# A change to a kernel

A Trainium2 kernel in raw Bass. Each change is traced through the code before it is run; then its result is given, and at the end why.

## The inputs

The reference program's inputs, by name, type and shape:

~~~text
x: float32 [6250, 256]
src: int32 [100000]
dst: int32 [100000]
edge_weight: float32 [100000]
L0_gnn_W: float32 [256, 256]
L0_ffn_gate_w: float32 [256, 16]
L0_ffn_gate_b: float32 [16]
L0_ffn_w1: float32 [16, 256, 512]
L0_ffn_b1: float32 [16, 512]
L0_ffn_w2: float32 [16, 512, 256]
L0_ffn_b2: float32 [16, 256]
L0_ffn_gamma: float32 [256]
L0_ffn_beta: float32 [256]
~~~

## The kernel

This version passes the check below. Parts that the changes do not touch are left out, as marked.

~~~python
import concourse.bass as bass
from concourse import mybir
from contextlib import ExitStack
# ... lines 4 to 12 stand in the diff
        self.base, self.per, self.turn, self.n = self.base + turns * self.per, 0, 0, 0
    def __call__(self, instruction):
        instruction.then_inc(self.done, 1)
        self.n += 1
        self.engine.wait_ge(self.done, self.turn * self.per + (self.base + self.n))
def await_turn(engine, sem, turn, per, value):
    if isinstance(turn, int):
        if per * turn + value > 0:
            engine.wait_ge(sem, per * turn + value)
    else:
        engine.wait_ge(sem, turn * per + value)
def gnn_moe_kernel(nc, x, src, dst, edge_weight, gnn_w, gate_w, gate_b, w1, b1, w2, b2, gamma, beta, out):
    fp32, bf16, i32, u32 = mybir.dt.float32, mybir.dt.bfloat16, mybir.dt.int32, mybir.dt.uint32
    ALU, ACT, AX = mybir.AluOpType, mybir.ActivationFunctionType, mybir.AxisListType
    ds = bass.ds
    P = 128
    N, D = x.shape
    NE = src.shape[0]
    EX, _, F = w1.shape
    EPS = 1e-5
    NB = D // P
    NW = -(-N // P)
    WB = 7
    WT = NW // WB
    assert WB * WT == NW
    NP = NW * P
    LASTW = N - (NW - 1) * P
    GT = 8
    GE = GT * P
    NG = -(-NE // GE)
# ... lines 43 to 45 left out
    COPIES = 4
    JUNK = NP
    ROWS = NP + P
    GB = 2
# ... lines 50 to 53 left out
    FB = F // P
# ... lines 55 to 62 left out
    acc = [nc.dram_tensor(f"acc{c}", [ROWS, D], fp32).ap() for c in range(COPIES)]
    ctx = ExitStack()
    with ctx:
        def sb(name, shape, dt):
            return ctx.enter_context(nc.sbuf_tensor(name, shape, dt))
        def bank(name, shape, dt=fp32):
            return ctx.enter_context(nc.psum_tensor(name, shape, dt))
        def sem(name):
            return ctx.enter_context(nc.semaphore(name))
        zeros = sb("zeros", [P, 10 * D], fp32)
        ones = sb("ones", [P, P], fp32)
        ident = sb("ident", [P, P], fp32)
# ... lines 75 to 79 left out
        before = sb("before", [P, P], fp32)
        eps = sb("eps", [P, 1], fp32)
        x1 = sb("x1", [P, NW, D], fp32)
# ... lines 83 to 102 left out
        w1_sb = sb("w1_sb", [P, 2, NB, F], fp32)
        w2_sb = sb("w2_sb", [P, 2, FB, D], fp32)
# ... lines 105 to 110 left out
        def sb(name, shape, dt):
            return layer1.enter_context(nc.sbuf_tensor(name, shape, dt))
# ... lines 113 to 118 left out
        def sb(name, shape, dt):
            return prepare.enter_context(nc.sbuf_tensor(name, shape, dt))
# ... lines 121 to 140 left out
        bk = [bank(f"bank{i}", [P, 512]) for i in range(8)]
# ... lines 142 to 158 left out
        later_in = sem("later_in")
        b1_in = sem("b1_in")
        b1_turned = sem("b1_turned")
        w_t = sem("w_t")
        wT_ready = sem("wT_ready")
        mv_ready = sem("mv_ready")
        std_ready = sem("std_ready")
        shift_ready = sem("shift_ready")
        xn_ready = sem("xn_ready")
        xn_turned = sem("xn_turned")
        xnT_ready = sem("xnT_ready")
        h_done = sem("h_done")
        h_copied = sem("h_copied")
        h_stored = sem("h_stored")
        src_stored = sem("src_stored")
        table_ready = sem("table_ready")
        table_stored = sem("table_stored")
        table_back = sem("table_back")
        floats_ready = sem("floats_ready")
        cols_turned = sem("cols_turned")
        cols_taken = sem("cols_taken")
        src_b_in = [sem(f"src_b_in{q}") for q in range(GB)]
        h_in = [sem(f"h_in{q}") for q in range(GB)]
        gathered = sem("gathered")
        rows_ready = sem("rows_ready")
        dst_ready = sem("dst_ready")
        pick_ready = sem("pick_ready")
        mixed = sem("mixed")
        mix_ready = sem("mix_ready")
# ... lines 188 to 193 stand in the diff
                body(t)
        RING = 4
        A = ROWS // P
        ZA = zeros.shape[1] // D
        def earlier(j):
            return j - RING + 1 if j >= RING else (j + RING if j + RING < WB else j) - WB + 1
        with nc.Block() as block:
            @block.sync
            def _(sp):
                sp.wait_ge(pads_set, 3)
                for rows, given in ((src_rows, src), (dst_rows, dst), (wgt_rows, edge_weight)):
                    sp.dma_start(rows[0:FULL, :], given[0:FULL * GE].rearrange("(g e) -> g e", e=GE)).then_inc(edges_in, 16)
                    sp.dma_start(rows[FULL:FULL + 1, 0:REST], given[FULL * GE:NE].rearrange("(g e) -> g e", g=1)).then_inc(edges_in, 16)
                sp.dma_start(w_rows[:], gnn_w.rearrange("(b p) d -> p b d", p=P)).then_inc(w_in, 16)
                sp.dma_start(b1_rows[:], b1.rearrange("e (b p) -> (e b) p", p=P)).then_inc(b1_in, 16)
                for t in range(WT - 1):
                    sp.dma_start(x1[:, t * WB:(t + 1) * WB, :],
                                 x[t * WB * P:(t + 1) * WB * P, :].rearrange("(w p) d -> p w d", p=P)).then_inc(x_in, 16)
                sp.wait_ge(pads_set, 4)
                w0 = (WT - 1) * WB
                sp.dma_start(x1[:, w0:NW - 1, :],
                             x[w0 * P:(NW - 1) * P, :].rearrange("(w p) d -> p w d", p=P)).then_inc(x_in, 16)
                sp.dma_start(x1[0:LASTW, NW - 1, :], x[(NW - 1) * P:N, :]).then_inc(x_in, 16)
                sp.wait_ge(edges_in, 96)
                sp.dma_start(src_dram, src_rows[:]).then_inc(src_stored, 16)
                sp.wait_ge(table_ready, 1)
                sp.dma_start(table_dram, table[:]).then_inc(table_stored, 16)
                sp.wait_ge(table_stored, 16)
                sp.dma_start(table_b[:], table_dram.partition_broadcast(P)).then_inc(table_back, 16)
                sp.dma_start(acc[0][0:(NW - 1) * P, :].rearrange("(p a) d -> p (a d)", p=P),
                             x[0:(NW - 1) * P, :].rearrange("(p a) d -> p (a d)", p=P)).then_inc(acc_init, 16)
                sp.dma_start(acc[0][(NW - 1) * P:N, :], x[(NW - 1) * P:N, :]).then_inc(acc_init, 16)
                sp.wait_ge(zero_set, 1)
                sp.dma_start(acc[0][N:NP, :], zeros[0:NP - N, 0:D]).then_inc(acc_init, 16)
                sp.dma_start(acc[0][NP:ROWS, :], zeros[:, 0:D]).then_inc(acc_init, 16)
                for c in range(1, COPIES):
                    rows = acc[c].rearrange("(p a) d -> p (a d)", p=P)
# ... lines 231 to 233 left out
                for to, given in ((gate_bb, gate_b), (b2_b, b2), (gamma_b, gamma), (beta_b, beta)):
                    sp.dma_start(to[:], given.partition_broadcast(P)).then_inc(later_in, 16)
                def body(t):
                    sp.wait_ge(h_copied, t * WB + WB)
                    sp.dma_start(h_rows_dram[ds(t * (WB * P), WB * P), :].rearrange("(w p) d -> p w d", p=P),
                                 x1[:, ds(t * WB, WB), :]).then_inc(h_stored, 16)
# ... lines 240 to 243 left out
                sp.wait_ge(acc_init, 16 * (4 + (COPIES - 1) * A // ZA))
            @block.gpsimd
            def _(pool):
# ... lines 247 to 250 left out
                pool.memset(x1[:, NW - 1, :], 0.0).then_inc(pads_set, 1)
                link(pool.memset(ident[:], 0.0))
                pool.affine_select(out=ident[:], in_=ident[:], compare_op=ALU.not_equal, fill=1.0, base=0,
                                   pattern=[[-1, P]], channel_multiplier=1).then_inc(consts, 1)
                link(pool.memset(ones[:], 1.0))
                pool.affine_select(out=before[:], in_=ones[:], compare_op=ALU.is_gt, fill=0.0, base=0,
                                   pattern=[[-1, P]], channel_multiplier=1).then_inc(consts, 1)
                pool.memset(ones_b[:], 1.0).then_inc(consts, 1)
                pool.affine_select(out=upper_f[:], in_=ones[:], compare_op=ALU.is_gt, fill=0.0, base=0,
                                   pattern=[[1, P]], channel_multiplier=-1).then_inc(consts, 1)
                pool.iota(iota_i[:], [[1, P]], base=0, channel_multiplier=0).then_inc(consts, 1)
                pool.iota(part_i[:], [[0, 1]], base=0, channel_multiplier=1).then_inc(consts, 1)
# ... lines 263 to 265 left out
            def _(act):
                def copy_h(t, j):
                    act.wait_ge(h_done, t * WB + (j + 1))
                    act.sem_inc(act_steps, 1)
                    act.activation(x1[:, ds(t * WB + j, 1), :].rearrange("p w d -> p (w d)"), bk[4 + j % RING][:, 0:D],
# ... lines 271 to 274 left out
                def body(t):
                    for j in range(WB):
                        await_turn(act, xn_turned, t, WB, j + 1 - WB)
                        act.activation(xn[:, j, :], x1[:, ds(t * WB + j, 1), :].rearrange("p w d -> p (w d)"), ACT.Identity,
# ... lines 279 to 281 left out
                        elif not isinstance(t, int):
# ... lines 283 to 287 left out
            def _(dve):
# ... lines 289 to 304 left out
                for n, field in enumerate((DST, SRC, WGT)):
                    for half in range(2):
                        dve.wait_ge(cols_turned, 2 * n + half + 1)
                        v.tensor_copy(cols[:, :, field, 4 * half:4 * half + 4],
                                      bk[6 + half][:, 0:4 * NG].rearrange("p (j g) -> p g j", j=4)).then_inc(cols_taken, 1)
                for b in range(NB):
                    dve.wait_ge(w_t, b + 1)
                    v.tensor_copy(wT[:, b, :], bk[b][:, 0:D]).then_inc(wT_ready, 1)
                dve.wait_ge(b1_turned, 1)
                v.tensor_copy(b1_cols[:], bk[2][:, 0:EX * FB]).then_inc(b1_taken, 1)
                dve.wait_ge(x_in, 16 * (WT + 1))
                with dve.Fori(0, WT) as t:
                    for j in range(WB):
                        s = v.bn_stats(stats[:, ds(t * WB + j, 1), :].rearrange("p w s -> p (w s)"),
                                       x1[:, ds(t * WB + j, 1), :].rearrange("p w d -> p (w d)"))
# ... lines 320 to 327 left out
                def body(t):
                    for j in range(WB):
                        dve.wait_ge(xn_turned, t * WB + (j + 1))
                        await_turn(dve, h_done, t, WB, j + 1 - WB)
                        v.tensor_copy(xnT[:, j, :, :], bk[j % RING][:, 0:D].rearrange("p (b n) -> p b n", b=NB)).then_inc(xnT_ready, 1)
# ... lines 333 to 349 left out
            def _(pe):
                pe.wait_ge(consts, 7)
                for n, rows in enumerate((dst_rf, src_rf, wgt_rows)):
                    pe.wait_ge(floats_ready, min(n + 1, 2))
                    for half in range(2):
                        if n > 0:
                            pe.wait_ge(cols_taken, 2 * n + half - 1)
                        for j in range(4):
                            e = (4 * half + j) * P
                            s = nc.tensor.transpose(bk[6 + half][:, j * NG:(j + 1) * NG], rows[:, e:e + P], ident[0:NG, 0:NG])
                        s.then_inc(cols_turned, 1)
                pe.wait_ge(w_in, 16)
                for b in range(NB):
                    for a in range(NB):
                        s = nc.tensor.transpose(bk[b][:, a * P:(a + 1) * P], w_rows[:, a, b * P:(b + 1) * P], ident[:])
                    s.then_inc(w_t, 1)
                pe.wait_ge(b1_in, 16)
                nc.tensor.transpose(bk[2][:, 0:EX * FB], b1_rows[:], ident[0:EX * FB, 0:EX * FB]).then_inc(b1_turned, 1)
# ... lines 368 to 370 left out
                def product(t, j):
                    pe.wait_ge(xnT_ready, t * WB + (j + 1))
                    await_turn(pe, h_copied, t, WB, earlier(j))
                    for b in range(NB):
                        s = nc.tensor.matmul(bk[4 + j % RING][:, 0:D], xnT[:, j, b, :], wT[:, b, :],
                                             start=b == 0, stop=b == NB - 1)
                    s.then_inc(h_done, 1)
                def body(t):
                    for j in range(WB):
                        pe.wait_ge(xn_ready, t * WB + (j + 1))
                        await_turn(pe, xnT_ready, t, WB, earlier(j))
                        for b in range(NB):
                            s = nc.tensor.transpose(bk[j % RING][:, b * P:(b + 1) * P], xn[:, j, b * P:(b + 1) * P], ident[:])
                        s.then_inc(xn_turned, 1)
                        if j > 0:
                            product(t, j - 1)
                        elif not isinstance(t, int):
                            product(t - 1, WB - 1)
                turn_loop(pe, body)
                product(WT - 1, WB - 1)
        prepare.close()
        def sb(name, shape, dt):
            return layer1.enter_context(nc.sbuf_tensor(name, shape, dt))
        cols_s = sb("cols_s", [P, GB, 5, GT], fp32)
        src_b = sb("src_b", [P, GB, GE], i32)
        h_buf = sb("h_buf", [P, GB, GT, D], fp32)
        dup = sb("dup", [P, GB, GT], fp32)
        row_f = sb("row_f", [P, GB, GT], fp32)
        row_i = sb("row_i", [P, GB, GT], i32)
        dst_i = sb("dst_i", [P, GB, GT], i32)
        merge = sb("merge", [P, GB, GT, P], fp32)
        pick = sb("pick", [P, GB, GT, P], fp32)
        mix = sb("mix", [P, 2, 2, P], fp32)
        msg = sb("msg", [P, 4, 2, D], fp32)
        def turns(engine, body):
# ... lines 406 to 411 stand in the diff
                def body(i):
                    for q in range(GB):
                        await_turn(sp, pick_ready, i, GB * GT, GT * (q + 1) - GB * GT)
                        sp.dma_start(src_b[:, q, :], src_dram[ds(i * GB + q, 1), :].to_broadcast([P, GE])).then_inc(src_b_in[q], 16)
                        slow = sp.value_load(table_i[0:1, ds(i * (2 * GB) + (2 * q + 1), 1)], min_val=0, max_val=1)
                        lo = sp.value_load(table_i[0:1, ds(i * (2 * GB) + 2 * q, 1)], min_val=0, max_val=NP - P)
                        await_turn(sp, summed, i, PT, PAIRS * (q + 1) - PT)
                        sp.sem_inc(sp_steps, 1)
# ... lines 420 to 425 stand in the diff
                def settled():
                    pool.sem_inc(pool_steps, 1)
                def body(i):
                    for q in range(GB):
                        pool.wait_ge(dst_ready, i * GB + (q + 1))
                        slow = pool.value_load(table_i[0:1, ds(i * (2 * GB) + (2 * q + 1), 1)], min_val=0, max_val=1)
                        with pool.If(slow == 1):
                            await_turn(pool, summed, i, PT, PAIRS * (q + 1) - PT)
                            settled()
                            for j in range(GT):
                                pool.indirect_dma_start(h_buf[:, q, j, :], None, h_rows_dram,
                                                        bass.IndirectOffsetOnAxis(ap=dst_i[:, q, j:j + 1], axis=0)).then_inc(gathered, 16)
                            pool.wait_ge(gathered, pool.value_load(gathers_i[0:1, ds(i * GB + q, 1)], min_val=16 * GT, max_val=16 * GT * NG))
                            pool.sem_inc(h_in[q], 16)
                        pool.wait_ge(rows_ready, i * GB + (q + 1))
                        for j in range(GT):
                            u = q * GT + j
                            c = u % COPIES
                            if j % 2 == 0:
                                pool.wait_ge(msg_ready, i * PT + (u // 2 + 1))
                            per = 16 * GB * GT // COPIES
                            await_turn(pool, added[c], i, per, 16 * (u // COPIES))
                            settled()
                            pool.indirect_dma_start(acc[c], bass.IndirectOffsetOnAxis(ap=row_i[:, q, j:j + 1], axis=0),
                                                    msg[:, (u // 2) % 4, j % 2, :], None,
                                                    compute_op=ALU.add).then_inc(added[c], 16)
                turns(pool, body)
                for c in range(COPIES):
                    pool.wait_ge(added[c], 16 * NG * GT // COPIES)
            @block.vector
            def _(dve):
                link = Chain(dve, dve_step)
                v = nc.vector
                def body(i):
                    link.enter(i, 3 * GB)
                    for q in range(GB):
                        link(v.tensor_copy(cols_s[:, q, :, :], cols[:, ds(i * GB + q, 1), :, :].rearrange("p g f j -> p (g f) j")))
                        await_turn(dve, summed, i, PT, PAIRS * (q + 1) - PT)
                        v.tensor_copy(dst_i[:, q, :], cols_s[:, q, DST, :]).then_inc(dst_ready, 1)
                        await_turn(dve, mixed, i, PT, PAIRS * (q + 1) - PT)
# ... lines 466 to 476 left out
                        for c in range(COPIES):
                            per = 16 * GB * GT // COPIES
                            await_turn(dve, added[c], i, per, 16 * GT // COPIES * (q + 1) - per)
# ... lines 480 to 482 left out
            def _(pe):
                def sums(i, k, slow):
# ... lines 485 to 488 left out
                    await_turn(pe, msg_ready, i, PT, k + 1 - 4)
                    for e in range(2):
                        j = (2 * k + e) % GT
                        s = nc.tensor.matmul(bk[2 + k % 4][:, e * D:(e + 1) * D], mix[:, k % 2, e, :],
                                             h_buf[:, q, ds(slow * j, 1), :].rearrange("p j d -> p (j d)"), start=True, stop=True)
                    s.then_inc(summed, 1)
                def body(i):
                    prev = i - 1
                    slow = None
                    for k in range(PT):
                        q = k // PAIRS
                        pe.wait_ge(pick_ready, i * (GB * GT) + (2 * k + 2))
                        await_turn(pe, mix_ready, i, PT, k + 1 - 2)
                        for e in range(2):
                            j = (2 * k + e) % GT
                            s = nc.tensor.matmul(bk[k % 2][:, e * P:(e + 1) * P], pick[:, q, j, :], merge[:, q, j, :], start=True, stop=True)
                        s.then_inc(mixed, 1)
                        if k == 0:
                            if isinstance(i, int):
# ... lines 508 to 517 left out
                sums(GTURNS - 1, PT - 1, sl)
            @block.scalar
            def _(act):
                def take_msg(i, k):
                    act.wait_ge(summed, i * PT + (k + 1))
                    for c in ((2 * k) % COPIES, (2 * k + 1) % COPIES):
                        per = 16 * GB * GT // COPIES
                        await_turn(act, added[c], i, per, 16 * ((2 * k - 8) // COPIES + 1))
                    act.activation(msg[:, k % 4, :, :], bk[2 + k % 4][:, 0:2 * D].rearrange("p (e d) -> p e d", e=2),
                                   ACT.Copy).then_inc(msg_ready, 1)
                def body(i):
                    for k in range(PT):
                        act.wait_ge(mixed, i * PT + (k + 1))
                        await_turn(act, summed, i, PT, k + 1 - 2)
                        act.activation(mix[:, k % 2, :, :], bk[k % 2][:, 0:2 * P].rearrange("p (e m) -> p e m", e=2),
                                       ACT.Copy).then_inc(mix_ready, 1)
                        if k > 0:
                            take_msg(i, k - 1)
                        elif not isinstance(i, int):
                            take_msg(i - 1, PT - 1)
                turns(act, body)
                take_msg(GTURNS - 1, PT - 1)
        layer1.close()
        def window_turns(engine, body):
            body(0, 0, 2)
            with engine.Fori(0, (WT - 3) // 2) as i:
                body(i * 2 + 1, 1, 2)
                body(i * 2 + 2, 0, 2)
            body(WT - 2, 1, 1)
            body(WT - 1, 0, 0)
# ... lines 548 to 556 stand in the diff
        rs = sb("rs", [P, WB], fp32)
        sh = sb("sh", [P, WB], fp32)
        xr = [sb(f"xr{q}", [P, WB, RW], fp32) for q in range(2)]
        xrT = sb("xrT", [P, 2, NB, P], fp32)
        logits = sb("logits", [P, WB, EX], fp32)
        top8 = sb("top8", [P, WB, 8], fp32)
        idx8 = sb("idx8", [P, WB, 8], u32)
        choice = sb("choice", [P, WB, 2], fp32)
        hot_f = sb("hot_f", [P, K2, EX], fp32)
        hot = sb("hot", [P, K2, EX], bf16)
        hot_sum = sb("hot_sum", [P, EX], fp32)
        ranks = sb("ranks", [P, K2, EX], fp32)
        slot_f = sb("slot_f", [P, K2], fp32)
        slot_i = sb("slot_i", [P, 2, K2], i32)
# ... lines 571 to 577 stand in the diff
        mv2_ready = sem("mv2_ready")
        std2_ready = sem("std2_ready")
        norm2_ready = sem("norm2_ready")
        xr_ready = sem("xr_ready")
        xr_turned = sem("xr_turned")
        xrT_ready = sem("xrT_ready")
        gated = sem("gated")
        logits_taken = sem("logits_taken")
        hot_ready = sem("hot_ready")
        ranked = sem("ranked")
        slots_ready = sem("slots_ready")
        sent = [sem(f"sent{q}") for q in range(2)]
        gate_own = sem("gate_own")
        counted = sem("counted")
        counts_ready = sem("counts_ready")
        tiles_ready = sem("tiles_ready")
        fill_set = sem("fill_set")
# ... lines 595 to 610 stand in the diff
                with sp.Fori(0, EX // 2) as i:
                    for q in range(2):
                        e = i * 2 + q
                        count = sp.value_load(counts_i[0:1, ds(e, 1)], min_val=0, max_val=NP)
                        sp.dma_start(slots_dram[ds(e * CAP + count, P), :], filler[:, q, :]).then_inc(filled, 16)
                sp.wait_ge(filled, 16 * EX)
            @block.gpsimd
            def _(pool):
                def body(t, q, more):
                    pool.wait_ge(slots_ready, t + 1)
                    pool.sem_inc(pool_steps, 1)
                    for n in range(K2):
                        pool.indirect_dma_start(slots_dram, bass.IndirectOffsetOnAxis(ap=slot_i[:, q, n:n + 1], axis=0),
                                                xr[q][:, n // 2, :], None).then_inc(sent[q], 16)
                window_turns(pool, body)
                pool.wait_ge(sent[0], 16 * K2 * ((WT + 1) // 2))
# ... lines 627 to 634 stand in the diff
                    if q == 0:
                        await_turn(act, sent[0], t, 8 * K2, 0)
                    else:
                        await_turn(act, sent[1], t, 8 * K2, -8 * K2)
                    act.wait_ge(norm2_ready, t + 1)
                    for j in range(WB):
                        act.activation(xr[q][:, j, 0:D], x1[:, ds(t * WB + j, 1), :].rearrange("p w d -> p (w d)"),
                                       ACT.Identity, bias=sh[:, j:j + 1], scale=rs[:, j:j + 1]).then_inc(xr_ready, 1)
                    for j in range(WB):
                        act.wait_ge(xr_turned, t * WB + (j + 1))
                        await_turn(act, gated, t, WB, j - 1)
                        act.activation(xrT[:, j % 2, :, :], bk[j % 2][:, 0:D].rearrange("p (b n) -> p b n", b=NB),
                                       ACT.Copy).then_inc(xrT_ready, 1)
                window_turns(act, body)
                act.wait_ge(gap_ready, 1)
                act.activation(ratio[:], gap[:], ACT.Exp).then_inc(ratio_ready, 1)
            @block.tensor
            def _(pe):
                def turn_window(t, q, j):
                    pe.wait_ge(xr_ready, t * WB + (j + 1))
                    await_turn(pe, xrT_ready, t, WB, j - 1)
# ... lines 656 to 662 stand in the diff
                        await_turn(pe, x1_ready, t, 1, 0)
# ... lines 664 to 670 stand in the diff
                    await_turn(pe, logits_taken, t, 1, 0)
                    turn_window(t, q, 0)
                    for j in range(WB):
                        if j + 1 < WB:
                            turn_window(t, q, j + 1)
                        pe.wait_ge(xrT_ready, t * WB + (j + 1))
                        for b in range(NB):
# ... lines 678 to 685 stand in the diff
                    for n in range(1, K2):
                        nc.tensor.matmul(bk[3][:, n * EX:K2 * EX], ones_b[:], hot[:, 0:K2 - n, :].rearrange("p n e -> p (n e)"),
                                         start=False, stop=False, skip_group_check=True)
                    nc.tensor.matmul(bk[3][:, 0:K2 * EX].rearrange("p (n e) -> p n e", e=EX), ones_b[:],
# ... lines 690 to 698 stand in the diff
            @block.vector
            def _(dve):
                link = Chain(dve, gate_own)
                v = nc.vector
                def sum_and_measure(t):
                    dve.wait_ge(x1_in[0], t * 16 + 16)
                    for j in range(0, WB, 2):
                        n = min(2, WB - j)
                        dve.wait_ge(parts_summed, t * WB + (j + n))
                        here = x1[:, ds(t * WB + j, n), :]
                        s = v.tensor_tensor(here, here, bk[4 + j // 2][:, 0:n * D].rearrange("p (w d) -> p w d", d=D), ALU.add)
                    link(s)
                    dve.sem_inc(x1_ready, 1)
                    for j in range(WB):
                        s = v.bn_stats(stats2[:, j, :], x1[:, ds(t * WB + j, 1), :].rearrange("p w d -> p (w d)"))
                    link(s)
                    dve.sem_inc(dve_steps, 1)
                    for j in range(WB):
                        s = v.bn_aggr(mv2[:, j, :], stats2[:, j, :])
                    s.then_inc(mv2_ready, 1)
                def norm_factors(t):
                    dve.wait_ge(std2_ready, t + 1)
                    await_turn(dve, xr_ready, t, WB, 0)
                    link(v.reciprocal(rs[:], std2[:]))
                    link(v.scalar_tensor_tensor(sh[:], mv2[:, :, 0], -1.0, rs[:], ALU.mult, ALU.mult))
# ... lines 724 to 731 stand in the diff
                    s = v.tensor_tensor(logits[:], bk[2][:, 0:WB * EX].rearrange("p (w e) -> p w e", e=EX),
                                        gate_bb[:, None, :].to_broadcast([P, WB, EX]), ALU.add)
                    link(s)
                    dve.sem_inc(logits_taken, 1)
                    for j in range(WB):
                        s = v.max(top8[:, j, :], logits[:, j, :])
                    link(s)
                    dve.sem_inc(dve_steps, 1)
                    for j in range(WB):
                        s = v.max_index(idx8[:, j, :], top8[:, j, :], logits[:, j, :])
                    link(s)
                    v.tensor_copy(top2[:, ds(t * WB, WB), :], top8[:, :, 0:2])
                    link(v.tensor_copy(choice[:], idx8[:, :, 0:2]))
                    for k in range(2):
                        s = v.tensor_tensor(hot_f[:].rearrange("p (w k) e -> p w k e", k=2)[:, :, k, :],
                                            iota_f[:, None, 0:EX].to_broadcast([P, WB, EX]),
                                            choice[:, :, k:k + 1].to_broadcast([P, WB, EX]), ALU.is_equal)
                    link(s)
                    v.tensor_reduce(hot_sum[:], hot_f[:].rearrange("p n e -> p e n"), AX.X, ALU.add)
                    link(v.tensor_copy(hot[:], hot_f[:]))
                    dve.sem_inc(hot_ready, 1)
                    dve.wait_ge(ranked, t + 1)
                    link(v.tensor_tensor(ranks[:], bk[3][:, 0:K2 * EX].rearrange("p (n e) -> p n e", e=EX),
                                         expert_base[:, None, :].to_broadcast([P, K2, EX]), ALU.add))
                    link(v.tensor_tensor(ranks[:], ranks[:], hot_f[:], ALU.mult))
                    v.tensor_tensor(carry_f[:], carry_f[:], hot_sum[:], ALU.add)
                    link(v.tensor_reduce(slot_f[:], ranks[:], AX.X, ALU.add))
                    v.tensor_copy(carry[:], carry_f[:])
                    v.tensor_copy(xr[q][:, :, TOKEN], tok[:])
                    v.tensor_copy(xr[q][:, :, CHOICE], choice[:, :, 0])
# ... lines 762 to 767 stand in the diff
                        sum_and_measure(t + 2)
                for q in range(2):
                    v.memset(xr[q][:, :, D:RW], 0.0)
                v.memset(carry_f[:], 0.0)
                v.memset(carry[:], 0.0)
                link(v.memset(filler[:], 0.0))
                for j in range(WB):
                    v.tensor_scalar(tok[:, j:j + 1], part_f[:], float(j * P), None, ALU.add)
                v.tensor_scalar(expert_base[:], iota_f[:, 0:EX], float(CAP), None, ALU.mult)
                for q in range(2):
                    v.tensor_scalar(filler[:, q, TOKEN:TOKEN + 1], part_f[:], float(NP + q * P), None, ALU.add)
# ... lines 779 to 785 stand in the diff
                link(v.tensor_copy(counts_f[:], bk[0][0:1, 0:EX]))
                v.tensor_copy(counts_i[:], counts_f[:]).then_inc(counts_ready, 1)
                link(v.tensor_scalar(ntiles_i[:], counts_f[:], float(P - 1), None, ALU.add))
                link(v.tensor_scalar(ntiles_i[:], ntiles_i[:], P.bit_length() - 1, None, ALU.arith_shift_right))
                link(v.tensor_scalar(ntiles_f[:], ntiles_i[:], 1.0, None, ALU.max))
                link(v.tensor_tensor_scan(ends_f[:], ones[0:1, 0:EX], ntiles_f[:], 0.0, ALU.mult, ALU.add))
                v.memset(tiles_i[:, 0:1], 0)
                link(v.tensor_copy(tiles_i[:, 1:EX + 1], ends_f[:]))
                v.tensor_tensor(gap[:], top2[:, :, 1], top2[:, :, 0], ALU.subtract).then_inc(gap_ready, 1)
                dve.wait_ge(ratio_ready, 1)
                link(v.tensor_scalar(total[:], ratio[:], 1.0, None, ALU.add))
                link(v.reciprocal(first_w[:], total[:]))
                link(v.tensor_tensor(second_w[:], ratio[:], first_w[:], ALU.mult))
        gate_stage.close()
        xn2 = ctx.enter_context(nc.sbuf_tensor("xn2", [P, NW, D], fp32))
        expert_stage = ctx.enter_context(ExitStack())
        def sb(name, shape, dt):
            return expert_stage.enter_context(nc.sbuf_tensor(name, shape, dt))
        xt = sb("xt", [P, RW], fp32)
        xtT = sb("xtT", [P, NB, P], fp32)
        held = sb("held", [P, 2], fp32)
        other = sb("other", [P, 1], fp32)
        to_i = sb("to_i", [P, 2, 1], i32)
        start_i = sb("start_i", [P, 3], i32)
        hT = sb("hT", [P, FB, P], fp32)
        y_sb = sb("y_sb", [P, 2, D], fp32)
        xt_in = sem("xt_in")
        xt_turned = sem("xt_turned")
        xt_read = sem("xt_read")
        xtT_ready = sem("xtT_ready")
# ... lines 816 to 823 left out
        def experts(engine, start, tile, end):
            with engine.Fori(0, EX // 2) as i:
                for q in range(2):
                    e = i * 2 + q
                    lo = engine.value_load(tiles_i[0:1, ds(e, 1)], min_val=0, max_val=MAXT)
                    hi = engine.value_load(tiles_i[0:1, ds(e + 1, 1)], min_val=1, max_val=MAXT)
                    start(i, e, q)
                    with engine.Fori(lo, hi) as s:
# ... lines 832 to 835 left out
        def nothing(*_):
            pass
        with nc.Block() as block:
            @block.sync
            def _(sp):
# ... lines 841 to 854 left out
            def _(pool):
# ... lines 856 to 876 left out
            def _(act):
                act.sem_inc(hT_ready, 1)
                def norm_input(w):
                    act.activation(xn2[:, ds(w, 1), :].rearrange("p w d -> p (w d)"), x1[:, ds(w, 1), :].rearrange("p w d -> p (w d)"),
                                   ACT.Identity, bias=shift2[:, ds(w, 1)], scale=rstd2[:, ds(w, 1)]).then_inc(xn2_ready, 1)
                def start(i, e, q):
                    for n in range(WE):
                        norm_input(e * WE + n)
                def tile(i, e, q, s, lo):
                    act.wait_ge(down_done, s + 1)
                    for f in range(FB):
                        act.wait_ge(up_done, s * FB + (f + 1))
                        act.activation(hT[:, f, :], bk[f][:, 0:P], ACT.Relu,
                                       bias=b1_cols[:, ds(e * FB + f, 1)]).then_inc(hT_ready, 1)
                def end(i, e, q, hi):
                    act.wait_ge(down_done, hi + 1)
                    act.sem_inc(sp_steps, 1)
                    with act.If(i < EX // 2 - 1):
                        load_expert(act, (e + 2).with_bounds(min_val=2, max_val=EX - 1), q)
                    act.nop()
                experts(act, start, tile, end)
                for n in range(WE * EX, NW):
                    norm_input(n)
            @block.tensor
            def _(pe):
                def turn_tile():
                    for b in range(NB):
                        s = nc.tensor.transpose(bk[4][:, b * P:(b + 1) * P], xt[:, b * P:(b + 1) * P], ident[:])
                    s.then_inc(xt_turned, 1)
                pe.sem_inc(down_done, 1)
                pe.sem_inc(xt_turned, 1)
# ... lines 908 to 914 stand in the diff
                    pe.wait_ge(hT_ready, s * FB + 1)
                    for f in range(FB):
                        for b in range(NB):
                            m = nc.tensor.matmul(bk[f][:, 0:P], w1_sb[:, q, b, f * P:(f + 1) * P], xtT[:, b, :],
                                                 start=b == 0, stop=b == NB - 1)
                        m.then_inc(up_done, 1)
                    pe.wait_ge(xt_in, s * 16 + 32)
                    turn_tile()
                    pe.wait_ge(y_ready, s + 1)
                    for f in range(FB):
                        pe.wait_ge(hT_ready, s * FB + (f + 2))
                        m = nc.tensor.matmul(bk[5][:, 0:D], hT[:, f, :], w2_sb[:, q, f, :], start=f == 0, stop=f == FB - 1)
                    m.then_inc(down_done, 1)
                experts(pe, start, tile, nothing)
            @block.vector
            def _(dve):
                link = Chain(dve, expert_own)
                v = nc.vector
                def take_tile():
                    v.tensor_copy(held[:], xt[:, TOKEN:CHOICE + 1]).then_inc(xt_read, 1)
                    v.tensor_copy(xtT[:], bk[4][:, 0:D].rearrange("p (b n) -> p b n", b=NB)).then_inc(xtT_ready, 1)
                dve.sem_inc(xt_read, 1)
                dve.sem_inc(y_ready, 1)
                link(v.memset(y_sb[:], 0.0))
                for n in range(3):
                    s = v.tensor_scalar(start_i[:, n:n + 1], part_f[:], float(2 * NP + (2 + n) * P), None, ALU.add)
                s.then_inc(first_set, 1)
                dve.wait_ge(xt_turned, 2)
                take_tile()
                def add_beta(w, n):
                    dve.wait_ge(xn2_ready, w + n)
                    here = x1[:, ds(w, n), :]
# ... lines 947 to 949 left out
                def tile(i, e, q, s, lo):
# ... lines 951 to 961 left out
                    v.tensor_tensor(y_sb[:, ds(s & 1, 1), :].rearrange("p a d -> p (a d)"), bk[5][:, 0:D], b2_b[:, ds(e, 1), :].rearrange("p e d -> p (e d)"), ALU.add).then_inc(y_ready, 1)
# ... lines 963 to 966 left out
        def sb(name, shape, dt):
            return last_stage.enter_context(nc.sbuf_tensor(name, shape, dt))
# ... lines 969 to 984 left out
        with nc.Block() as block:
            @block.sync
            def _(sp):
                def load(t, q):
                    await_turn(sp, mv3_ready, t, 1, -1)
                    if q == 0:
                        await_turn(sp, out_sent[0], t, 8, 0)
                    else:
                        await_turn(sp, out_sent[1], t, 8, -8)
                    for k, to in enumerate((ya[q], yb[q])):
                        sp.dma_start(to[:], y_dram[ds(t * (WB * P) + k * NP, WB * P), :].rearrange("(w p) d -> p w d", p=P)).then_inc(y_in[q], 16)
                def body(t, q, more):
                    if more > 0:
                        load(t + 1, 1 - q)
                    if more == 0:
# ... lines 1000 to 1011 left out
            def _(act):
                def body(t, q, more):
# ... lines 1014 to 1021 left out
            def _(pool):
                def body(t, q, more):
# ... lines 1024 to 1027 left out
                    pool.tensor_tensor(yb[q][:], yb[q][:], x1[:, ds(t * WB, WB), :], ALU.add).then_inc(out_ready, 1)
                window_turns(pool, body)
            @block.vector
            def _(dve):
                link = Chain(dve, last_own)
                v = nc.vector
                def body(t, q, more):
                    link.enter(t, 5)
# ... lines 1036 to 1079 left out
~~~

## The check

Each version is built for the chip and then run in the instruction-level simulator with its race detector on. The run must end, and the outputs must be finite and agree with the reference within bounds. A version can fail by a data race, a semaphore race, a deadlock, NaN or inf, wrong values, a read of memory that it has not written, or a refusal by the build. The simulator fills memory that was never written with NaN and refuses most reads of bytes that still belong to an earlier tile.

## Change 1, to the kernel above

~~~diff
--- before.py
+++ after.py
@@ -4,9 +4,9 @@
 class Chain:
     def __init__(self, engine, done):
         self.engine, self.done, self.base, self.n, self.per, self.turn = engine, done, 0, 0, 0, 0
-    def enter(self, turn, per):
+    def enter(self, turn, per, first=0):
         if not self.per:
-            self.base += self.n
+            self.base += self.n - first * per
         self.turn, self.per, self.n = turn, per, 0
     def leave(self, turns):
         assert self.n == self.per, (self.n, self.per)
@@ -188,6 +188,7 @@
         summed = sem("summed")
         msg_ready = sem("msg_ready")
         added = [sem(f"added{c}") for c in range(COPIES)]
+        w_expert_in = [sem(f"w_expert_in{q}") for q in range(2)]
         def turn_loop(engine, body):
             body(0)
             with engine.Fori(1, WT) as t:
@@ -406,6 +407,9 @@
             body(0)
             with engine.Fori(1, GTURNS) as i:
                 body(i)
+        def load_expert(engine, e, q):
+            engine.dma_start(w1_sb[:, q, :, :], w1[ds(e, 1), :, :].rearrange("e (b p) f -> p (e b) f", p=P)).then_inc(w_expert_in[q], 16)
+            engine.dma_start(w2_sb[:, q, :, :], w2[ds(e, 1), :, :].rearrange("e (b p) d -> p (e b) d", p=P)).then_inc(w_expert_in[q], 16)
         with nc.Block() as block:
             @block.sync
             def _(sp):
@@ -420,6 +424,8 @@
                         with sp.If(slow == 0):
                             sp.dma_start(h_buf[:, q, 0, :], h_rows_dram[ds(lo, P), :]).then_inc(h_in[q], 16)
                         sp.nop()
+                for q in range(2):
+                    load_expert(sp, q, q)
                 turns(sp, body)
             @block.gpsimd
             def _(pool):
@@ -548,9 +554,8 @@
         gate_stage = ctx.enter_context(ExitStack())
         def sb(name, shape, dt):
             return gate_stage.enter_context(nc.sbuf_tensor(name, shape, dt))
-        WD = WB * D
         K2 = 2 * WB
-        parts = [sb(f"part{c}", [P, WB, D], fp32) for c in range(1, COPIES)]
+        parts = [[sb(f"part{c}_{q}", [P, WB, D], fp32) for c in range(1, COPIES)] for q in range(2)]
         stats2 = sb("stats2", [P, WB, 6], fp32)
         mv2 = sb("mv2", [P, WB, 2], fp32)
         std2 = sb("std2", [P, WB], fp32)
@@ -571,7 +576,6 @@
         gap = sb("gap", [P, NW], fp32)
         ratio = sb("ratio", [P, NW], fp32)
         total = sb("total", [P, NW], fp32)
-        w1_in = [sem(f"w1_in{q}") for q in range(2)]
         x1_in = [sem(f"x1_in{c}") for c in range(COPIES)]
         parts_summed = sem("parts_summed")
         x1_ready = sem("x1_ready")
@@ -595,16 +599,13 @@
         filled = sem("filled")
         gap_ready = sem("gap_ready")
         ratio_ready = sem("ratio_ready")
-        def load_expert(engine, e, q):
-            engine.dma_start(w1_sb[:, q, :, :], w1[ds(e, 1), :, :].rearrange("e (b p) f -> p (e b) f", p=P)).then_inc(w1_in[q], 16)
-            engine.dma_start(w2_sb[:, q, :, :], w2[ds(e, 1), :, :].rearrange("e (b p) d -> p (e b) d", p=P)).then_inc(w1_in[q], 16)
         with nc.Block() as block:
             @block.sync
             def _(sp):
                 def body(t, q, more):
-                    await_turn(sp, parts_summed, t, WB, 0)
+                    await_turn(sp, parts_summed, t, WB, -WB)
                     for c in range(COPIES):
-                        to = x1[:, ds(t * WB, WB), :] if c == 0 else parts[c - 1][:]
+                        to = x1[:, ds(t * WB, WB), :] if c == 0 else parts[q][c - 1][:]
                         sp.dma_start(to, acc[c][ds(t * (WB * P), WB * P), :].rearrange("(w p) d -> p w d", p=P)).then_inc(x1_in[c], 16)
                 window_turns(sp, body)
                 sp.wait_ge(counts_ready, 1)
@@ -627,8 +628,6 @@
                 pool.wait_ge(sent[1], 16 * K2 * (WT // 2))
             @block.scalar
             def _(act):
-                for q in range(2):
-                    load_expert(act, q, q)
                 def body(t, q, more):
                     act.wait_ge(mv2_ready, t + 1)
                     act.activation(std2[:], mv2[:, :, 1], ACT.Sqrt, bias=eps[:]).then_inc(std2_ready, 1)
@@ -656,7 +655,7 @@
                     for b in range(NB):
                         s = nc.tensor.transpose(bk[j % 2][:, b * P:(b + 1) * P], xr[q][:, j, b * P:(b + 1) * P], ident[:])
                     s.then_inc(xr_turned, 1)
-                def sum_parts(t, windows):
+                def sum_parts(t, q, windows):
                     if windows[0] == 0:
                         for c in range(1, COPIES):
                             pe.wait_ge(x1_in[c], t * 16 + 16)
@@ -664,7 +663,7 @@
                     pe.sem_inc(pe_steps, 1)
                     for j in windows:
                         for c in range(1, COPIES):
-                            s = nc.tensor.matmul(bk[4 + j // 2][:, (j % 2) * D:(j % 2 + 1) * D], ident[:], parts[c - 1][:, j, :],
+                            s = nc.tensor.matmul(bk[4 + j // 2][:, (j % 2) * D:(j % 2 + 1) * D], ident[:], parts[q][c - 1][:, j, :],
                                                  start=c == 1, stop=c == COPIES - 1)
                         s.then_inc(parts_summed, 1)
                 def body(t, q, more):
@@ -678,8 +677,10 @@
                             s = nc.tensor.matmul(bk[2][:, j * EX:(j + 1) * EX], xrT[:, j % 2, b, :], gate_sb[:, b, :],
                                                  start=b == 0, stop=b == NB - 1)
                         s.then_inc(gated, 1)
+                    if isinstance(t, int) and t == 0:
+                        sum_parts(1, 1, range(WB))
                     if more == 2:
-                        sum_parts(t + 2, range(0, 3))
+                        sum_parts(t + 2, q, range(0, 3))
                     pe.wait_ge(hot_ready, t + 1)
                     nc.tensor.matmul(bk[3][:, 0:K2 * EX], upper[:], hot[:].rearrange("p n e -> p (n e)"),
                                      start=True, stop=False, skip_group_check=True)
@@ -690,9 +691,8 @@
                                      carry[:, None, :].to_broadcast([P, K2, EX]),
                                      start=False, stop=True, skip_group_check=True).then_inc(ranked, 1)
                     if more == 2:
-                        sum_parts(t + 2, range(3, WB))
-                for t in range(2):
-                    sum_parts(t, range(WB))
+                        sum_parts(t + 2, q, range(3, WB))
+                sum_parts(0, 0, range(WB))
                 window_turns(pe, body)
                 pe.wait_ge(counted, 1)
                 nc.tensor.matmul(bk[0][0:1, 0:EX], ones_b[:, 0:1], carry[:], start=True, stop=True).then_inc(counted, 1)
@@ -724,8 +724,9 @@
                     v.tensor_copy(rstd2[:, ds(t * WB, WB)], rs[:])
                     v.tensor_copy(shift2[:, ds(t * WB, WB)], sh[:]).then_inc(norm2_ready, 1)
                 def body(t, q, more):
-                    if more == 2:
-                        link.enter(t, 15)
+                    starts = isinstance(t, int) and t == 0
+                    if more == 2 and not starts:
+                        link.enter(t, 15, first=1)
                     elif more == 1:
                         link.leave(WT - 2)
                     dve.wait_ge(gated, t * WB + WB)
@@ -762,6 +763,8 @@
                     link(v.tensor_copy(slot_i[:, q, :], slot_f[:]))
                     link(v.tensor_scalar(tok[:], tok[:], float(WB * P), None, ALU.add))
                     dve.sem_inc(slots_ready, 1)
+                    if starts:
+                        sum_and_measure(1)
                     if more > 0:
                         norm_factors(t + 1)
                     if more > 1:
@@ -779,7 +782,6 @@
                 link(v.memset(filler[:, :, CHOICE:CHOICE + 1], -1.0))
                 sum_and_measure(0)
                 norm_factors(0)
-                sum_and_measure(1)
                 window_turns(dve, body)
                 dve.sem_inc(counted, 1)
                 dve.wait_ge(counted, 2)
@@ -908,7 +910,7 @@
                 pe.wait_ge(xt_in, 16)
                 turn_tile()
                 def start(i, e, q):
-                    pe.wait_ge(w1_in[q], i * 32 + 32)
+                    pe.wait_ge(w_expert_in[q], i * 32 + 32)
                     pe.sem_inc(pe_steps, 1)
                 def tile(i, e, q, s, lo):
                     pe.wait_ge(xtT_ready, s + 1)
~~~

### Trace

1. Hunks in order.
 - `Chain.enter` gains `first`; base becomes `base + n - first * per`.
 - `w_expert_in` (two semaphores) is created early and `w1_in` is removed.
 - `load_expert` moves up. Its first two calls go from the scalar queue in the gate block to the sync queue in the message block, writing `w1_sb` and `w2_sb`.
 - `parts` becomes two sets of three tiles. The sync wait on `parts_summed` drops by WB.
 - `sum_parts` takes `q`. `sum_parts(1, 1, range(WB))` moves into PE `body(0)`.
 - DVE `sum_and_measure(1)` moves from before `window_turns` to the end of `body(0)`. `link.enter` is skipped at t = 0.
 - The PE expert `start` waits on the renamed semaphore.

2. Sizes. `bk[...][:, 0:2 * D]` in a bank of 512 words bounds D at 256, and WB = 7. `acc_init` waits on `(COPIES - 1) * A // ZA` with ZA = 10 and A = NW + 1. NW is 7·WT with WT odd, so NW = 49 and WT = 7 fit. `window_turns` then runs t = 0, then 1 to 4 in the loop, then 5 (more = 1), then 6 (more = 0), with q = t % 2.

3. Space. Three more tiles of 7·256·4 = 7168 bytes add 21504 bytes per partition, so `parts` takes 43008. `xr` adds about 17.5 KiB and `xrT` 2 KiB, for a gate stage near 66 KiB. `xn2` alone is 49 KiB and, being in `ctx`, lives on beside the last stage. The last stage's `ya[q]` and `yb[q]`, filled WB windows at a time, add four times 7 KiB, or 77 KiB together with `xn2`. The larger peak is already in the passing kernel, so space closes.

4. Chain arithmetic. Is the count right when `enter` first runs at t = 1? Let K be the links made by the prologue and `body(0)`. `enter(t, 15, first=1)` gives base = K - 15. The first wait at t = 1 is 15 + K - 15 + 1 = K + 1, as needed.
 Links per trip: logits, max, max_index, choice, hot_f, hot, two for ranks, slot_f, slot_i and tok are 11. `norm_factors` adds 2 and `sum_and_measure` adds 2, total 15. At t = 2 the base term is K + 15, and four trips end at K + 60. `leave(5)` sets K - 15 + 75 = K + 60. This closes.

5. Expert weights. `w1_sb` and `w2_sb` come from `ctx`, so no stage reuses their bytes. Each load adds 32 to `w_expert_in[q]`, and PE waits `i * 32 + 32`. The next load of slot q comes from the scalar queue after `act.wait_ge(down_done, hi + 1)`. Each expert has at least one tile (`ALU.max` with 1.0), so that wait follows PE's weight wait. The later increment and overwrite are therefore ordered.

6. `parts` reuse. Sync at t waits `parts_summed >= 7t - 7`. For t = 0 it is skipped, for t = 1 it does not bind, for t = 2 it is 7 and for t = 6 it is 35. Window t writes `parts[t % 2]`, last read by window t - 2, whose seventh increment makes 7(t - 1). The reuse is ordered.

7. Can two loads in flight on one `x1_in[c]` meet the wrong wait? Loads 0 and 1 are now issued back to back for every c. The Trainium skill (DMA: Bandwidth & Descriptors) warns that two DMAs in flight sharing a semaphore can let a wait pass early. The kernel before the change already had this on `x1_in[0]`: PE's sums need only copies 1 to 3, so sync issued window t while `x1_in[0]` of t - 1 could be in flight. That version passes, which suggests but does not prove that the detector accepts it for c = 1 to 3. This remains a possible fault.

8. Order of the sums in turn 0, on PE.
 - Prologue: `sum_parts(0, 0, range(WB))` waits `x1_in[c] >= 16`; its `x1_ready` wait is skipped (value 0). `parts_summed` reaches 7.
 - `body(0, 0, 2)`: transposes and gating follow `xr_ready`, fed by DVE `norm_factors(0)` through ACT. `gated` reaches 7.
 - `sum_parts(1, 1, range(WB))`: waits `x1_in[c] >= 32`, which sync supplies freely, then `await_turn(pe, x1_ready, t, 1, 0)` with t = 1, so `x1_ready >= 1`. DVE gave that in `sum_and_measure(0)`. `parts_summed` reaches 14.
 - `if more == 2: sum_parts(t + 2, q, range(0, 3))`: t + 2 = 2 and `windows[0] == 0`, so both waits are taken: `x1_in[c] >= 48` (sync needs `parts_summed >= 7`, met) and `x1_ready >= 2`.
 - Only after that come `pe.wait_ge(hot_ready, t + 1)` and the matmul with `.then_inc(ranked, 1)`.

9. Who raises `x1_ready` to 2? The only increment is `dve.sem_inc(x1_ready, 1)` in `sum_and_measure`. The gate block's sync, gpsimd and scalar programs are printed in full and never touch it. `sum_and_measure(0)` gives 1; the second comes from `sum_and_measure(1)`.

10. Where is DVE then? After the prologue it enters `body(0)`: waits `gated >= 7`, computes logits, top8, idx8 and hot, does `dve.sem_inc(hot_ready, 1)`, then `dve.wait_ge(ranked, t + 1)`, which is `ranked >= 1`. The `if starts: sum_and_measure(1)` stands after `slots_ready`, beyond this wait. DVE waits for `ranked` = 1 from PE, while PE waits for `x1_ready` = 2 from DVE before it can issue the `ranked` matmul.

11. Could PE run past its wait, or `ranked` come from elsewhere? `ranked` is raised only by the `carry` matmul in PE `body`, behind `sum_parts(2, ...)` in PE's own stream. Could the `x1_ready` wait be outside the path taken? It sits at the indentation of the `for c` inside `if windows[0] == 0`, and `range(0, 3)` starts at 0. Both engines therefore stop in turn 0.

12. Would later trips be sound? At t = 1 PE would need `x1_ready >= 3`, given by `sum_and_measure(2)` at the end of DVE `body(0)`. The cycle belongs to turn 0 alone, because `sum_and_measure(1)` used to run before `window_turns`.

13. Ranking. The shared-count question on `x1_in` is only possible. The cycle between PE at `x1_ready >= 2` and DVE at `ranked >= 1` holds on every schedule and every input. The forecast is a deadlock in the first turn of the gate block.

Verdict before the run: it deadlocks (chance of passing: 2 in 100).

### Result

The version failed with a semaphore race.

~~~text
SemaphoreRace: DVE (I-3565) waits for semaphore $156 x1_in0 >= 16, which can be met by SP (I-2355) (incremented it to 16) and also by SP (I-2385) (incremented it to 32): on hardware the wait may pass after either.
~~~

## Trying a fix

Step 7's fault: SP I-2355 and I-2385 load windows 0 and 1 unordered, both raising $156 x1_in0, so DVE I-3565 cannot tell them apart at 16. Each parity needs its own `x1_in` counts, for every copy; the cycle of steps 8 to 10 must be opened too.

~~~diff
--- before.py
+++ after.py
@@ -577,5 +577,5 @@
         ratio = sb("ratio", [P, NW], fp32)
         total = sb("total", [P, NW], fp32)
-        x1_in = [sem(f"x1_in{c}") for c in range(COPIES)]
+        x1_in = [[sem(f"x1_in{c}_{q}") for c in range(COPIES)] for q in range(2)]
         parts_summed = sem("parts_summed")
         x1_ready = sem("x1_ready")
@@ -607,5 +607,5 @@
                     for c in range(COPIES):
                         to = x1[:, ds(t * WB, WB), :] if c == 0 else parts[q][c - 1][:]
-                        sp.dma_start(to, acc[c][ds(t * (WB * P), WB * P), :].rearrange("(w p) d -> p w d", p=P)).then_inc(x1_in[c], 16)
+                        sp.dma_start(to, acc[c][ds(t * (WB * P), WB * P), :].rearrange("(w p) d -> p w d", p=P)).then_inc(x1_in[q][c], 16)
                 window_turns(sp, body)
                 sp.wait_ge(counts_ready, 1)
@@ -659,5 +659,5 @@
                     if windows[0] == 0:
                         for c in range(1, COPIES):
-                            pe.wait_ge(x1_in[c], t * 16 + 16)
+                            pe.wait_ge(x1_in[q][c], t * 8 + (16 - 8 * q))
                         await_turn(pe, x1_ready, t, 1, 0)
                     pe.sem_inc(pe_steps, 1)
@@ -701,6 +701,6 @@
                 link = Chain(dve, gate_own)
                 v = nc.vector
-                def sum_and_measure(t):
-                    dve.wait_ge(x1_in[0], t * 16 + 16)
+                def sum_and_measure(t, q):
+                    dve.wait_ge(x1_in[q][0], t * 8 + (16 - 8 * q))
                     for j in range(0, WB, 2):
                         n = min(2, WB - j)
@@ -752,4 +752,6 @@
                     link(v.tensor_copy(hot[:], hot_f[:]))
                     dve.sem_inc(hot_ready, 1)
+                    if starts:
+                        sum_and_measure(1, 1)
                     dve.wait_ge(ranked, t + 1)
                     link(v.tensor_tensor(ranks[:], bk[3][:, 0:K2 * EX].rearrange("p (n e) -> p n e", e=EX),
@@ -764,10 +766,8 @@
                     link(v.tensor_scalar(tok[:], tok[:], float(WB * P), None, ALU.add))
                     dve.sem_inc(slots_ready, 1)
-                    if starts:
-                        sum_and_measure(1)
                     if more > 0:
                         norm_factors(t + 1)
                     if more > 1:
-                        sum_and_measure(t + 2)
+                        sum_and_measure(t + 2, q)
                 for q in range(2):
                     v.memset(xr[q][:, :, D:RW], 0.0)
@@ -781,5 +781,5 @@
                     v.tensor_scalar(filler[:, q, TOKEN:TOKEN + 1], part_f[:], float(NP + q * P), None, ALU.add)
                 link(v.memset(filler[:, :, CHOICE:CHOICE + 1], -1.0))
-                sum_and_measure(0)
+                sum_and_measure(0, 0)
                 norm_factors(0)
                 window_turns(dve, body)
~~~

Window t + 2 raises the counts of window t only after `parts_summed` shows that PE summed window t, so neither wait counts a foreign load. Moving `sum_and_measure(1, 1)` before the `ranked` wait gives PE its `x1_ready` of 2 and leaves the chain's total unchanged. Four more semaphores are the build's risk. Copy 0 still rests on completion order behind copies 1 to 3, as in the passing kernel, so a pass is likely. Chance of passing: 83 in 100.

The patched version passed the check.

The run confirms that no semaphore race and no deadlock remains in the check; it was not run on a chip. The patch cures the race by giving each parity its own counts. Neither its split of `x1_in` nor its move of `sum_and_measure` was tested alone, and the failing run never showed the cycle. Part of the deferral is given up: DVE takes window 1's sums before it ranks window 0.

## Why change 1 failed

A wait for a DMA's count is safe from another DMA's increment it did not count only if that increment is ordered after the wait or after the counted ones. At t = 0 `await_turn` emits no wait; at t = 1 its register-held value is 0, always met. No wait then orders the second load, and the order within one engine does not hold across the 16.

Before the change, window 1 waited for `parts_summed >= 7`, which PE reached only after `x1_in[1]` to `x1_in[3]`. Copy 0 is issued ahead of them on the same queue, and its 128 partitions use the same 16 engines. By the Trainium skill's DMA page, a semaphore increment lands after every earlier write from its engine, so those full counts also cover copy 0. The same order still protects copy 0 in the patched version.

A chip can be harmed: the same page says that a later DMA's partial increments can fill an earlier count, with stale reads observed.

The trace in hindsight. Step 7 found the right place but left it open. It argued that the kernel before the change "already had this on `x1_in[0]`", which is false: the counts of copies 1 to 3 also show that copy 0 has landed. It did not compare the two gates at t = 1: 7 before, 0 after, although step 6 had noted that "for t = 1 it does not bind".

Step 13 then ranked this as only possible, below the deadlock. The SP loads and DVE's first wait come before turn 0's cycle, so the race is met first.

The cycle in steps 8 to 11 follows from the printed code, but the failing run stopped on the race and did not show it.

To carry over. When double buffering loosens a loader's wait by one turn, check which turns now run with no binding wait and whether two DMAs in flight share a completion semaphore; if they do, give each slot its own semaphore, or order the later increment after the wait or after the counted ones, and compare the old gate's value with the new one before relying on the old kernel's pass.
